# A change to a kernel

A Trainium2 kernel in raw Bass. Each change is traced through the code before it is run; then its result is given, and at the end why.

## The inputs

From the reference program:

~~~python
kernel_name = 'mk_adaln_attn_ffn_d1_seqx_r8_28af5c'
~~~

The reference program's inputs, by name, type and shape:

~~~text
x: float32 [16, 128, 128]
cond_1024: float32 [16, 128]
L0_cond_gate_w: float32 [384, 4]
L0_cond_gate_b: float32 [4]
L0_cond_time_w: float32 [128, 8]
L0_cond_time_b: float32 [8]
L0_cond_ew1: float32 [4, 128, 512]
L0_cond_eb1: float32 [4, 512]
L0_cond_ew2: float32 [4, 512, 128]
L0_cond_eb2: float32 [4, 128]
L0_cond_sw1: float32 [128, 512]
L0_cond_sb1: float32 [512]
L0_cond_sw2: float32 [512, 128]
L0_cond_sb2: float32 [128]
L0_attn_in_proj_w: float32 [772, 128]
L0_attn_conv_w: float32 [512, 4]
L0_attn_conv_b: float32 [512]
L0_attn_dt_bias: float32 [4]
L0_attn_A_log: float32 [4]
L0_attn_D: float32 [4]
L0_attn_norm_w: float32 [256]
L0_attn_out_proj_w: float32 [128, 256]
L0_cond2_weight_matrix: float32 [256, 128]
L0_cond2_W_proj: float32 [128, 128]
L0_cond2_b_proj: float32 [128]
L0_ffn_w1: float32 [512, 128]
L0_ffn_b1: float32 [512]
L0_ffn_w2: float32 [128, 512]
L0_ffn_b2: float32 [128]
~~~

## The kernel

This version passes the check below. Parts that the changes do not touch are left out, as marked.

~~~python
import concourse.bass as bass
from concourse import mybir
from contextlib import ExitStack
class Order:
    def __init__(self, eng, sem):
        self.eng, self.sem, self.count, self.turn, self.per = eng, sem, 0, None, 0
    def step(self, ins):
        self.count += 1
        ins.then_inc(self.sem, 1)
        return self.count
    def wait(self, mark=None):
        mark = self.count if mark is None else mark
        self.eng.wait_ge(self.sem, mark if self.turn is None else self.turn * self.per + mark)
    def link(self, ins):
        self.step(ins)
        self.wait()
    def enter(self, turn, per):
        self.turn, self.per, self.first = turn, per, self.count
    def leave(self, turns):
        assert self.count - self.first == self.per, (self.count - self.first, self.per)
        self.turn, self.count = None, self.first + turns * self.per
class Stage:
    def __init__(self, eng, sem, per):
        self.eng, self.sem, self.per, self.base, self.n = eng, sem, per, None, per
    def group(self, g):
        assert self.n == self.per, (self.n, self.per)
        self.base, self.n = g * self.per, 0
    def step(self, ins):
        self.n += 1
        ins.then_inc(self.sem, 1)
        return self.n
    def wait(self, mark=None):
        self.eng.wait_ge(self.sem, self.base + (self.n if mark is None else mark))
    def link(self, ins):
        self.step(ins)
        self.wait()
def build(nc, x, cond, gate_w, gate_b, time_w, time_b, ew1, eb1, ew2, eb2, sw1, sb1, sw2, sb2,
# ... lines 38 to 42 left out
    ALU = mybir.AluOpType
    ACT = mybir.ActivationFunctionType
    AX = mybir.AxisListType
    P = 128
    B, L, DM = x.shape
    E = gate_w.shape[1]
    H = sw1.shape[1]
    HC = H // P
    DI = out_w.shape[1]
    JI = DI // P
    NH = dt_bias.shape[0]
    HD = DI // NH
    CD = conv_w.shape[0]
    JC = CD // P
    KW = conv_w.shape[1]
    F = f_w1.shape[0]
    FC = F // P
    GB = 4
    NG = B // GB
    GT = GB * L
    L3 = L // 3
    EPS = 1e-5
    MAGIC = 1.5 * 2.0 ** 23
    K = 2
    U = GB * K
    XS, WS, CS, IS = 8.0, 1024.0, 8.0, 64.0
    ctx = ExitStack()
    with ctx:
        def sb(name, shape, dt=f32):
            return ctx.enter_context(nc.sbuf_tensor(name, shape, dt))
        def sem(name):
            return ctx.enter_context(nc.semaphore(name))
        bank = [ctx.enter_context(nc.psum_tensor(f"bank{i}", [P, 512], f32)) for i in range(8)]
# ... lines 76 to 83 left out
        up_nat = sb("up_nat", [P, E + 1, H])
        up_hi = sb("up_hi", [P, (E + 1) * H], f16)
        up_lo = sb("up_lo", [P, (E + 1) * H], f16)
# ... lines 87 to 89 left out
        rows = sb("rows", [27, P])
        cols = sb("cols", [P, 27])
        C_SB1, C_CB, C_PB, C_NW, C_COND, C_END = 0, 4, 8, 9, 11, 27
        gate_w_sb = sb("gate_w_sb", [P, 3, E])
        gate_b_sb = sb("gate_b_sb", [B, E])
        time_w_sb = sb("time_w_sb", [P, 2 * E])
        time_b_sb = sb("time_b_sb", [B, 2 * E])
# ... lines 97 to 110 left out
        proj_sb = sb("proj_sb", [P, P])
# ... lines 112 to 129 left out
        thirds = sb("thirds", [P, B, 3])
# ... lines 131 to 174 left out
        u_T = sb("u_T", [P, B])
        uw = sb("uw", [B, P])
        uw_rest = sb("uw_rest", [B, 2, P])
        uw_parts = sb("uw_parts", [P, 3, P], bf16)
# ... lines 179 to 196 left out
        h_pre = ffn_work[:, 0, :].rearrange("p (b f) -> p b f", f=F)
        h_act = ffn_work[:, 1, :].rearrange("p (b f) -> p b f", f=F)
        q2_f = ffn_work[:, 3, :].rearrange("p (b f) -> p b f", f=F)
        halves = hid[:, :, :].rearrange("p u n -> p (u n)").bitcast(bf16).rearrange("p (k b f) -> p k b f", k=2, f=F)
        q2, q2_T = halves[:, 0], halves[:, 1]
        y_out = sb("y_out", [P, GB, DM])
        names = """bias_in down_s_in downs_in ident_ready
            shared_in experts_in rows_in gate_in in_in mix_in ffn_in out_sent
            v_order a_order p_order consts
            x_T_psum x_hi_ready x_lo_ready cols_psum cols_ready agg_psum agg_ready silu_ready gate_psum gl_ready
            prob_exp spread_ready sent_psum sent_ready gate_T_psum gate_T_ready slot_bias_psum slot_bias_ready
            w_slot_ready w_mask_T_ready up_hi_ready up_lo_ready
            up_s_done up_done pre_done gelu_s_done gelu_done down_s_done down_done y_s_copied y_added
# ... lines 210 to 220 left out
        ROWS = 5
        def col(c, n=1):
            return cols[:, c:c + n]
        def in_part(k):
            return slice(0, TAP0) if k is None else bass.ds(TAP0 + k * CD, CD)
        def grp(t, g):
            return t[:, bass.ds(g * GB, GB), :].rearrange("p b d -> p (b d)")
        block = ctx.enter_context(nc.Block())
        @block.sync
        def _(sp):
            for g in range(NG):
                sp.dma_start(x_tok[:, g * GB:(g + 1) * GB, :],
                             x[g * GB:(g + 1) * GB, :, :].rearrange("b t d -> t b d")).then_inc(x_in[g], 16)
            sp.dma_start(up_nat[:, E, :], sw1).then_inc(s["shared_in"], 16)
            sp.dma_start(up_nat[:, 0:E, :], ew1.rearrange("e d h -> d e h")).then_inc(s["experts_in"], 16)
            sp.dma_start(down[:, E * H:].rearrange("p (c d) -> p c d", d=DM),
                         sw2.rearrange("(c p) d -> p c d", p=P)).then_inc(s["down_s_in"], 16)
            sp.dma_start(down[:, 0:E * H].rearrange("p (c d) -> p c d", d=DM),
                         ew2.rearrange("e (c p) d -> p (e c) d", p=P)).then_inc(s["downs_in"], 16)
            for dst, src in ((eb1_rows[:, :], eb1), (b2_rows[0:E, :], eb2),
                             (b2_rows[E:E + 1, :], sb2.rearrange("(c p) -> c p", p=P))):
                sp.dma_start(dst, src).then_inc(s["bias_in"], 16)
            for dst, src in ((in_nat[:, :, :], in_w[0:6 * P, :].rearrange("(c p) d -> p c d", p=P)),
                             (in_nat_dt[:, :], in_w[6 * P:6 * P + NH, :]),
                             (conv_w_sb[:, :, :], conv_w.rearrange("(c p) k -> p c k", p=P)),
                             (dt_bias_sb[:, :], dt_bias.partition_broadcast(P)),
                             (A_sb[:, :], A_log.partition_broadcast(P)),
                             (D_all[:, :], D.partition_broadcast(P)),
                             (out_nat[:, :], out_w)):
                sp.dma_start(dst, src).then_inc(s["in_in"], 16)
            for dst, src in ((w1_nat[:, :, :], f_w1.rearrange("(c p) d -> p c d", p=P)), (w2_nat[:, :], f_w2),
                             (b1_sb[:, :], f_b1.partition_broadcast(P)), (b2_sb[:, :], f_b2.partition_broadcast(P))):
                sp.dma_start(dst, src).then_inc(s["ffn_in"], 16)
            sp.sem_inc(s["out_sent"], 16)
            with sp.Fori(0, NG) as g:
                sp.wait_ge(s["y_out_ready"], g + 2)
                sp.dma_start(out[bass.ds(g * GB, GB), :, :].rearrange("b t d -> t b d"),
                             y_out[:, :, :]).then_inc(s["out_sent"], 16)
            sp.wait_ge(s["out_sent"], 16 * (NG + 1))
        @block.gpsimd
        def _(pool):
            order = Order(pool, s["p_order"])
            order.link(pool.memset(ident[:, :], 0.0))
            order.link(pool.affine_select(out=ident[:, :], in_=ident[:, :], compare_op=ALU.not_equal, fill=1.0,
                                          base=0, pattern=[[-1, P]], channel_multiplier=1))
            pool.sem_inc(s["ident_ready"], 1)
            small = ((cond, C_COND), (sb1.rearrange("(c p) -> c p", p=P), C_SB1),
                     (conv_b.rearrange("(c p) -> c p", p=P), C_CB), (proj_b.rearrange("(c p) -> c p", p=P), C_PB),
                     (norm_w.rearrange("(c p) -> c p", p=P), C_NW))
            for src, c in small:
                pool.dma_start(rows[c:c + src.shape[0], :], src).then_inc(s["rows_in"], 16)
            assert len(small) == ROWS
            for dst, src in ((mix_sb[:, :, :], mix_w.rearrange("(k p) c -> p k c", p=P)), (proj_sb[:, :], proj_w)):
                pool.dma_start(dst, src).then_inc(s["mix_in"], 16)
            order.step(pool.memset(mask[:, :], 1.0))
            order.step(pool.memset(part[:, :], 1.0))
            order.step(pool.memset(lower[:, :, :], 1.0))
            order.step(pool.memset(ones[:, :], 1.0))
# ... lines 279 to 299 left out
            pool.sem_inc(s["consts"], 1)
            def bias_weights(g):
                pool.tensor_tensor(w_mask_T[:, :, :], w_T[:, bass.ds(g * GB, GB)].unsqueeze(2).broadcast_to([E + 1, GB, L]),
                                   mask_T[:, :].unsqueeze(1).broadcast_to([E + 1, GB, L]), ALU.mult)\
                    .then_inc(s["w_mask_T_ready"], 1)
            def residual(g):
                pool.wait_ge(s["y_added"], (g + 2) * GB)
                pool.tensor_tensor(grp(res, g), c_grp[:, :, :].rearrange("p b d -> p (b d)"), grp(x_tok, g), ALU.add)\
                    .then_inc(s["res_ready"], 1)
            def times_tap(k):
                pool.tensor_tensor(in_tap[:, :, :], in_nat[:, JI:, :],
                                   conv_w_sb[:, :, bass.ds(k, 1)].broadcast_to([P, JC, DM]), ALU.mult)\
                    .then_inc(s["in_tap_ready"], 1)
            pool.wait_ge(s["gate_T_ready"], 1)
            bias_weights(0)
            pool.wait_ge(s["in_in"], 16 * 7)
            times_tap(0)
            pool.wait_ge(s["wmean_ready"], 1)
            for k, (nat, q) in enumerate(((w1_nat[:, :, :].rearrange("p c d -> p (c d)"),
                                           w1_q[:, :, :].rearrange("p c d -> p (c d)")),
                                          (w2_nat[:, :], w2_q[:, :]))):
                order.link(pool.tensor_scalar(wtmp[:, k, :], nat, wscale[:, k:k + 1], MAGIC, ALU.mult, ALU.add))
                order.link(pool.tensor_scalar(wtmp[:, k, :], wtmp[:, k, :], MAGIC, 1.0, ALU.subtract, ALU.min))
                pool.tensor_scalar(q, wtmp[:, k, :], -1.0, None, ALU.max).then_inc(s["w_q_ready"], 1)
            with pool.Fori(0, NG - 1) as g:
                pool.wait_ge(s["down_s_done"], g + 1)
                bias_weights(g + 1)
                residual(g)
                pool.wait_ge(s["in_psum"], g + 2)
                times_tap(g + 1)
            residual(NG - 1)
            pool.wait_ge(s["out_ready"], 1)
            def times_D(g):
                pool.wait_ge(s["xbc_ready"], g * JC + JI)
                pool.wait_ge(s["y_g_ready"], (g + 1) * JI)
                pool.tensor_tensor(xD[:, :, :], xbc[:, 0:JI, :], D_col[:, :].unsqueeze(2).broadcast_to([P, JI, GT]),
                                   ALU.mult).then_inc(s["xD_ready"], 1)
            def norm_power(g):
                pool.wait_ge(s["ms_ready"], g + 1)
                pool.tensor_tensor(y_r[:, :], y_ms[:, :], minus_half[:, :], ALU.pow).then_inc(s["yr_ready"], 1)
            def add_b2(g):
                pool.wait_ge(s["r_grp_ready"], (g + 1) * GB)
                pool.tensor_tensor(res[:, bass.ds(g * GB, GB), :], r_grp[:, :, :],
                                   b2_sb[:, :].unsqueeze(1).broadcast_to([P, GB, DM]), ALU.add)\
                    .then_inc(s["res_b2_ready"], 1)
            def quant_power(g, k):
                pool.wait_ge(s[f"ms{k + 1}"], g + 1)
                pool.tensor_tensor(rr[:, k, :], ms[:, k, :], minus_half[:, :], ALU.pow)\
                    .then_inc(s[f"rr{k + 1}"], 1)
            def pool_turn(i, ssm=True, ffn=True):
                if ffn:
                    quant_power(i - 1, 0)
                if ssm:
                    times_D(i)
                    norm_power(i)
                if ffn:
                    quant_power(i - 1, 1)
                if ssm:
                    add_b2(i)
            pool.sem_inc(s["xD_ready"], 1)
            pool.sem_inc(s["res_b2_ready"], 1)
            pool_turn(0, ffn=False)
            with pool.Fori(1, NG) as i:
                pool_turn(i)
            pool_turn(NG, ssm=False)
        @block.scalar
        def _(act):
            for dst, src in ((gate_w_sb[:, :, :], gate_w.rearrange("(j p) e -> p j e", p=P)),
                             (gate_b_sb[:, :], gate_b.partition_broadcast(B)),
                             (time_w_sb[:, :], time_w),
                             (time_b_sb[:, :], time_b.partition_broadcast(B))):
                act.dma_start(dst, src).then_inc(s["gate_in"], 16)
            for g in range(NG):
                act.wait_ge(s["x_T_psum"], g + 1)
                act.activation(x_hi[:, g * GT:(g + 1) * GT], bank[g][:, :], ACT.Copy, scale=XS)\
                    .then_inc(s["x_hi_ready"], 1)
            act.wait_ge(s["cols_ready"], 1)
            act.activation(cond_silu[:, :], col(C_COND, B), ACT.Silu).then_inc(s["silu_ready"], 1)
            act.wait_ge(s["shared_in"], 16)
            act.activation(up_hi[:, E * H:], up_nat[:, E, :], ACT.Copy, scale=WS).then_inc(s["up_hi_ready"], 1)
            act.wait_ge(s["gl_ready"], 1)
            act.activation(prob[:, :], gl[:, :], ACT.Exp, bias=gmax[:, 0:1], accum_out=gsum[:, 0:1])\
                .then_inc(s["prob_exp"], 1)
            act.wait_ge(s["u_psum"], 1)
            act.activation(u_T[:, :], bank[3][:, 0:B], ACT.Gelu, bias=col(C_PB)).then_inc(s["u_ready"], 1)
            act.wait_ge(s["experts_in"], 16)
            for e in range(E):
                act.activation(up_hi[:, e * H:(e + 1) * H], up_nat[:, e, :], ACT.Copy, scale=WS)\
                    .then_inc(s["up_hi_ready"], 1)
            act.sem_inc(s["gelu_done"], 2)
            act.sem_inc(s["y_s_copied"], 1)
            def shared_gelu(g, c):
                act.wait_ge(s["up_s_done"], g * HC + c + 1)
                act.activation(hid_s[:, c, :], bank[c % 3][:, :], ACT.Gelu_apprx_tanh, bias=col(C_SB1 + c),
                               scale=1.0 / (XS * WS)).then_inc(s["gelu_s_done"], 1)
            def slot_gelu(g, u):
                act.wait_ge(s["pre_done"], g * U + u + 1)
                act.wait_ge(s["down_done"], g * U + u + 1)
                act.activation(hid[:, u % 4, :], pre[:, u % 2, :], ACT.Gelu_apprx_tanh).then_inc(s["gelu_done"], 1)
            def copy_shared(g, first):
                act.wait_ge(s["down_s_done"], g + 1)
                if not first:
                    act.wait_ge(s["c_T_psum"], g)
                    act.wait_ge(s["res_ready"], g)
                act.copy(c_grp[:, :, :].rearrange("p b d -> p (b d)"), bank[3][:, :]).then_inc(s["y_s_copied"], 1)
            def first_parts(g):
                act.wait_ge(s["c_T_psum"], g + 1)
                act.activation(c_hi[:, bass.ds(g * GT, GT)], bank[6][:, :], ACT.Copy, scale=CS)\
                    .then_inc(s["c_hi_ready"], 1)
            def in_first(k, n):
                act.wait_ge(s["in_psum"], n)
                at = in_part(k)
                act.activation(in_hi[:, at], bank[7][:, 0:TAP0 if k is None else CD], ACT.Copy, scale=IS)\
                    .then_inc(s["in_hi_ready"], 1)
# ... lines 414 to 450 left out
            def silu_x(g, j):
                act.wait_ge(s["xbc_psum"], g * JC + j + 1)
                if j < JI:
                    act.wait_ge(s["xs_T_psum"], (g + 1) * 2)
                    act.wait_ge(s["xD_ready"], g + 1)
                else:
                    act.wait_ge(s["g_psum"], g + 1)
                act.activation(xbc[:, j, :], bank[j % 2][:, :], ACT.Silu, bias=col(C_CB + j),
                               scale=1.0 / (CS * IS)).then_inc(s["xbc_ready"], 1)
            def silu_z(g, j):
                act.wait_ge(s["z_psum"], g * JI + j + 1)
                act.wait_ge(s["y_g_ready"], (g + 1) * JI)
                act.activation(z_act[:, j, :], bank[j][:, :], ACT.Silu, scale=1.0 / (CS * IS)).then_inc(s["z_ready"], 1)
            def squares(g):
                for j in range(JI):
                    act.wait_ge(s["y_g_ready"], (g + 1) * JI + j + 1)
                    act.activation(y_sq[:, j, :], y_g[:, j, :], ACT.Square).then_inc(s["y_sq_ready"], 1)
            def copy_r_T(g):
                act.wait_ge(s["rT_psum"], g + 1)
                act.copy(r_T[:, :], bank[2][:, :]).then_inc(s["rT_ready"], 1)
            def copy_e(g):
                act.wait_ge(s["e_psum"], g + 1)
                act.copy(grp(e_all, g), bank[3][:, :]).then_inc(s["e_ready"], 1)
            def squares_1(g):
                act.wait_ge(s["e_ready"], g + 2)
                for b in range(GB):
                    act.activation(sq_scr[:, b, 0:DM], e_all[:, bass.ds(g * GB + b, 1), :].rearrange("p b d -> p (b d)"),
                                   ACT.Square, accum_out=ssq[:, 0, b:b + 1]).then_inc(s["ssq1"], 1)
            def copy_q1_T(g):
                act.wait_ge(s["q1T_psum"], g + 1)
                act.copy(q1_T[:, :], bank[7][:, 0:GT // 2].bitcast(bf16)).then_inc(s["q1T_ready"], 1)
            def gelu(g, b):
                act.wait_ge(s["h_pre_ready"], g * GB + b + 1)
                act.activation(h_act[:, b, :], h_pre[:, b, :], ACT.Gelu).then_inc(s["h_act_ready"], 1)
            def squares_2(g, b):
                act.wait_ge(s["h_act_ready"], g * GB + b + 1)
                act.activation(sq_scr[:, b, :], h_act[:, b, :], ACT.Square,
                               accum_out=ssq[:, 1, b:b + 1]).then_inc(s["ssq2"], 1)
            def copy_q2_T(g, b):
                act.wait_ge(s["q2T_psum"], g * GB + b + 1)
                act.copy(q2_T[:, b, :], bank[5 + b % 2][:, 0:F // 2].bitcast(bf16)).then_inc(s["q2T_ready"], 1)
# ... lines 492 to 534 left out
        def _(dve):
            order = Order(dve, s["v_order"])
            v, link = nc.vector, order.link
            def exact_parts(whole, rest, parts, n):
                for k in range(3):
                    link(v.tensor_copy(parts[0:n, k, :], whole))
                    if k < 2:
                        link(v.tensor_tensor(rest[0:n, k, :], whole, parts[0:n, k, :], ALU.subtract))
                        whole = rest[0:n, k, :]
            for g in range(NG):
                dve.wait_ge(s["x_hi_ready"], g + 1)
                at = slice(g * GT, (g + 1) * GT)
                v.scalar_tensor_tensor(out=x_lo[:, at], in0=bank[g][:, :], scalar=XS, in1=x_hi[:, at],
                                       op0=ALU.mult, op1=ALU.subtract).then_inc(s["x_lo_ready"], 1)
                tokens = bank[g][:, :].rearrange("p (b t) -> p b t", t=L)
                order.step(v.tensor_reduce(thirds[:, g * GB:(g + 1) * GB, 0:2],
                                           tokens[:, :, 0:2 * L3].rearrange("p b (r t) -> p b r t", t=L3), AX.X, ALU.add))
                order.step(v.tensor_reduce(thirds[:, g * GB:(g + 1) * GB, 2:3], tokens[:, :, 2 * L3:], AX.X, ALU.add))
            order.wait()
            order.step(v.tensor_tensor(agg[:, 1, :], thirds[:, :, 0], thirds[:, :, 2], ALU.add))
            link(v.tensor_tensor(agg[:, 2, :], thirds[:, :, 1], thirds[:, :, 2], ALU.add))
            order.link(v.tensor_tensor(agg[:, 0, :], agg[:, 2, :], thirds[:, :, 0], ALU.add))
            order.step(v.tensor_scalar(agg[:, 0, :], agg[:, 0, :], 1.0 / L, None, ALU.mult))
            link(v.tensor_scalar(agg[:, 1:3, :], agg[:, 1:3, :], 1.0 / (L - L3), None, ALU.mult))
            dve.sem_inc(s["agg_ready"], 1)
            dve.wait_ge(s["cols_psum"], 1)
            v.tensor_copy(cols[:, :], bank[6][:, 0:C_END]).then_inc(s["cols_ready"], 1)
            dve.wait_ge(s["gate_in"], 64)
            dve.wait_ge(s["gate_psum"], 1)
            order.step(v.tensor_tensor(mod[:, :], bank[7][0:B, 16:16 + 2 * E], time_b_sb[:, :], ALU.add))
            link(v.tensor_tensor(gl[:, :], bank[7][0:B, 32:32 + E], gate_b_sb[:, :], ALU.add))
            link(v.scalar_tensor_tensor(out=gl[:, :], in0=mod[:, 0:E], scalar=1.0, in1=gl[:, :],
                                        op0=ALU.add, op1=ALU.mult))
            link(v.tensor_tensor(gl[:, :], gl[:, :], mod[:, E:2 * E], ALU.add))
            v.tensor_reduce(gmax[:, :], gl[:, :], AX.X, ALU.max, negate=True).then_inc(s["gl_ready"], 1)
            dve.wait_ge(s["prob_exp"], 1)
            link(v.reciprocal(gsum[:, :], gsum[:, :]))
# ... lines 572 to 608 left out
            dve.wait_ge(s["gate_T_psum"], 1)
            order.step(v.tensor_copy(pick_T[:, :, :].rearrange("e k b -> e (k b)"), bank[6][0:E, 0:K * B]))
            order.step(v.tensor_copy(w_T[:, :], bank[6][0:E + 1, 64:64 + B]))
            order.step(v.tensor_copy(mask_T[:, :], bank[6][0:E + 1, 128:256]))
            order.wait()
            dve.sem_inc(s["gate_T_ready"], 1)
            def up_second(e, n):
                dve.wait_ge(s["up_hi_ready"], n)
                v.scalar_tensor_tensor(out=up_lo[:, e * H:(e + 1) * H], in0=up_nat[:, e, :], scalar=WS,
                                       in1=up_hi[:, e * H:(e + 1) * H], op0=ALU.mult, op1=ALU.subtract)\
                    .then_inc(s["up_lo_ready"], 1)
            up_second(E, 1)
            dve.wait_ge(s["uw_psum"], 1)
            link(v.tensor_copy(uw[:, :], bank[3][0:B, 0:P]))
            dve.sem_inc(s["uw_ready"], 1)
            exact_parts(uw[:, :], uw_rest, uw_parts, B)
            for e in range(E):
                up_second(e, e + 2)
            dve.wait_ge(s["slot_bias_psum"], 1)
            link(v.tensor_copy(slot_bias[:, :, :, :].rearrange("p b k c -> p c k b"),
                               bank[7][:, 0:HC * K * B].rearrange("p (c k b) -> p c k b", k=K, b=B)))
            dve.sem_inc(s["slot_bias_ready"], 1)
            dve.sem_inc(s["c_lo_ready"], 1)
            dve.sem_inc(s["y_added"], GB)
            def slot_pre(g, u):
                dve.wait_ge(s["up_done"], g * U + u + 1)
                dve.wait_ge(s["gelu_done"], g * U + u + 1)
                bias = slot_bias[:, :, :, :].rearrange("p b k c -> p (b k) c")[:, bass.ds(g * U + u, 1), :]
                v.scalar_tensor_tensor(out=pre[:, u % 2, :].rearrange("p (c t) -> p c t", t=L),
                                       in0=bank[(u + 1) % 3][:, :].rearrange("p (c t) -> p c t", t=L),
                                       scalar=1.0 / (XS * WS),
                                       in1=bias.rearrange("p o c -> p (o c)").unsqueeze(2).broadcast_to([P, HC, L]),
                                       op0=ALU.mult, op1=ALU.add).then_inc(s["pre_done"], 1)
            def add_slots(g):
                dve.wait_ge(s["y_s_copied"], g + 2)
                dve.wait_ge(s["down_done"], 4 + (g + 1) * U)
                marks = []
                for k in range(K):
                    for b in range(GB):
                        if k:
                            dve.wait_ge(s["v_order"], v0 + g * GB + b + 1)
                        w = w_slot[:, bass.ds(g * GB + b, 1), k]
                        ins = v.scalar_tensor_tensor(out=c_grp[:, b, :], in0=bank[4 + k][:, b * DM:(b + 1) * DM],
                                                     scalar=w, in1=c_grp[:, b, :], op0=ALU.mult, op1=ALU.add)
                        ins.then_inc(s["y_added"] if k else s["v_order"], 1)
            def second_parts(g):
                dve.wait_ge(s["c_hi_ready"], g + 1)
                v.scalar_tensor_tensor(out=c_lo[:, bass.ds(g * GT, GT)], in0=bank[6][:, :], scalar=CS,
                                       in1=c_hi[:, bass.ds(g * GT, GT)], op0=ALU.mult, op1=ALU.subtract)\
                    .then_inc(s["c_lo_ready"], 1)
            def in_second(k, n):
                dve.wait_ge(s["in_hi_ready"], n)
                at = in_part(k)
                v.scalar_tensor_tensor(out=in_lo[:, at], in0=bank[7][:, 0:TAP0 if k is None else CD], scalar=IS,
                                       in1=in_hi[:, at], op0=ALU.mult, op1=ALU.subtract).then_inc(s["in_ready"], 1)
            def vector_group(g, more):
                for u in range(2, U):
                    slot_pre(g, u)
                if more:
                    slot_pre(g + 1, 0)
                    slot_pre(g + 1, 1)
                add_slots(g)
                in_second(g, g + 2)
                second_parts(g)
            slot_pre(0, 0)
            slot_pre(0, 1)
            in_second(None, 1)
            dve.wait_ge(s["out_psum"], 1)
# ... lines 677 to 720 left out
            def x_times_dt(g):
                for m in range(2):
                    dve.wait_ge(s["xs_T_psum"], g * 2 + 2 + m + 1)
                    dtb = dt_all[:, bass.ds(g * GB + 2 * m, 2), :].rearrange("p b h -> p (b h)")
                    v.tensor_tensor(x_dt[:, 2 * m:2 * m + 2, :].rearrange("p b (h q) -> p (b h) q", q=HD),
                                    bank[2 + m][:, :].rearrange("p (m q) -> p m q", q=HD),
                                    dtb.unsqueeze(2).broadcast_to([P, 2 * NH, HD]),
                                    ALU.mult).then_inc(s["x_dt_ready"], 1)
            def scan(g, b):
                dve.wait_ge(s["bc_psum"], g * GB + b + 1)
                if b >= 2:
                    dve.wait_ge(s["mix_ready"], g * GB + b - 1)
                v.tensor_tensor_scan(out=decay[:, b % 2, :], data0=bank[5 + b % 2][:, :],
                                     data1=ident4[:, :, :].rearrange("p h t -> p (h t)"), initial=0.0,
                                     op0=ALU.mult, op1=ALU.add).then_inc(s["scan_done"], 1)
# ... lines 736 to 756 left out
            def mean_square(g):
                dve.wait_ge(s["ss_psum"], g + 1)
                v.tensor_scalar(y_ms[:, :], bank[7][:, 0:GB], 1.0 / DI, EPS, ALU.mult, ALU.add)\
                    .then_inc(s["ms_ready"], 1)
            def add_residual(g):
                dve.wait_ge(s["yr_ready"], g + 1)
                dve.wait_ge(s["res_b2_ready"], g + 1)
                for b in range(GB):
                    v.scalar_tensor_tensor(out=r_grp[:, b, :], in0=bank[4][:, b * DM:(b + 1) * DM],
                                           scalar=y_r[:, b:b + 1],
                                           in1=res[:, bass.ds(g * GB + b, 1), :].rearrange("p b d -> p (b d)"),
                                           op0=ALU.mult, op1=ALU.add).then_inc(s["r_grp_ready"], 1)
            def largest_1(g):
                own_c.group(g)
                dve.wait_ge(s["e_ready"], g + 2)
                own_c.step(v.tensor_reduce(amax[:, 0, :], e_all[:, bass.ds(g * GB, GB), :], AX.X, ALU.max,
                                           apply_absolute_value=True))
            def mean_squares(g, k):
                dve.wait_ge(s[f"ssq{k + 1}"], (g + 1) * GB)
                v.tensor_scalar(ms[:, k, :], ssq[:, k, :], 1.0 / (DM, F)[k], EPS, ALU.mult, ALU.add)\
                    .then_inc(s[f"ms{k + 1}"], 1)
# ... lines 778 to 788 left out
            def round_1(g):
                for b in range(GB):
                    own_c.step(v.tensor_scalar(q1_f[:, b * DM:(b + 1) * DM],
                                               e_all[:, bass.ds(g * GB + b, 1), :].rearrange("p b d -> p (b d)"),
                                               qm[:, 0, b:b + 1], MAGIC, ALU.mult, ALU.add))
                own_c.wait()
                v.tensor_scalar(q1[:, :], q1_f[:, :], MAGIC, None, ALU.subtract).then_inc(s["q1_ready"], 1)
            def scale_h(g, b):
                dve.wait_ge(s["h_psum"], g * GB + b + 1)
                v.scalar_tensor_tensor(out=h_pre[:, b, :], in0=bank[5 + b % 2][:, :], scalar=qk[:, 0, b:b + 1],
                                       in1=b1_sb[:, :], op0=ALU.mult, op1=ALU.add).then_inc(s["h_pre_ready"], 1)
            def largest_2(g, b):
                dve.wait_ge(s["h_act_ready"], g * GB + b + 1)
                own_c.step(v.tensor_reduce(amax[:, 1, b:b + 1], h_act[:, b, :], AX.X, ALU.max,
                                           apply_absolute_value=True))
# ... lines 804 to 866 left out
        def _(pe):
            mm, tr = pe.matmul, pe.transpose
            pe.wait_ge(s["ident_ready"], 1)
            for g in range(NG):
                pe.wait_ge(x_in[g], 16)
                for b in range(GB):
                    ins = tr(bank[g][:, b * L:(b + 1) * L], x_tok[:, g * GB + b, :], ident[:, :])
                ins.then_inc(s["x_T_psum"], 1)
            pe.wait_ge(s["rows_in"], 16 * ROWS)
            tr(bank[6][:, 0:C_END], rows[:, :], ident[0:C_END, 0:C_END]).then_inc(s["cols_psum"], 1)
            pe.wait_ge(s["silu_ready"], 1)
            pe.wait_ge(s["gate_in"], 64)
            mm(bank[7][0:B, 16:16 + 2 * E], cond_silu[:, :], time_w_sb[:, :], start=True, stop=True)
            pe.wait_ge(s["agg_ready"], 1)
            for j in range(3):
                ins = mm(bank[7][0:B, 32:32 + E], agg[:, j, :], gate_w_sb[:, j, :], start=(j == 0), stop=(j == 2))
            ins.then_inc(s["gate_psum"], 1)
            pe.wait_ge(s["mix_in"], 32)
            mm(bank[3][:, 0:B], proj_sb[:, :], col(C_COND, B), start=True, stop=True).then_inc(s["u_psum"], 1)
            def three(dst, w_hi, w_lo, m_hi, m_lo):
                mm(dst, w_hi, m_hi, start=True, stop=False)
                mm(dst, w_hi, m_lo, start=False, stop=False)
                return mm(dst, w_lo, m_hi, start=False, stop=True)
            def shared_up(g, c, first=False):
                if c == 3:
                    pe.wait_ge(s["gelu_s_done"], g * HC + 1)
                elif not first:
                    pe.wait_ge(s["pre_done"], g * U - 2 + c)
                w = slice(E * H + c * P, E * H + (c + 1) * P)
                at = bass.ds(g * GT, GT)
                three(bank[c % 3][:, :], up_hi[:, w], up_lo[:, w], x_hi[:, at], x_lo[:, at])\
                    .then_inc(s["up_s_done"], 1)
            def shared_down(g):
                pe.wait_ge(s["y_s_copied"], g + 1)
                pe.wait_ge(s["gelu_s_done"], (g + 1) * HC)
                pe.wait_ge(s["w_mask_T_ready"], g + 1)
                for b in range(GB):
                    dst = bank[3][:, b * DM:(b + 1) * DM]
                    mm(dst, w_mask_T[:, b, :], b2_rows[:, :], start=True, stop=False)
                    for c in range(HC):
                        ins = mm(dst, hid_s[:, c, b * L:(b + 1) * L], down[:, E * H + c * DM:E * H + (c + 1) * DM],
                                 start=False, stop=(c == HC - 1))
                ins.then_inc(s["down_s_done"], 1)
            def slot_up(g, u, e_at):
                if u < 3:
# ... lines 912 to 920 left out
            def slot_down(g, u, e_at):
                if u < K:
                    pe.wait_ge(s["y_added"], (g + 1) * GB)
                pe.wait_ge(s["gelu_done"], 2 + g * U + u + 1)
                b, k = divmod(u, K)
                for c in range(HC):
                    ins = mm(bank[4 + k][:, b * DM:(b + 1) * DM], hid[:, u % 4, c * L:(c + 1) * L],
                             down[:, bass.ds(e_at + c * DM, DM)], start=(c == 0), stop=(c == HC - 1))
                ins.then_inc(s["down_done"], 1)
            def transpose_c(g):
                pe.wait_ge(s["y_added"], (g + 2) * GB)
                pe.wait_ge(s["c_lo_ready"], g + 1)
                for b in range(GB):
                    ins = tr(bank[6][:, b * L:(b + 1) * L], c_grp[:, b, :], ident[:, :])
                ins.then_inc(s["c_T_psum"], 1)
            def slot_experts(first, n):
                _, values = nc.values_load_multi_w_load_instructions(
                    offset[0:1, bass.ds(first, n)], engines=(mybir.EngineType.PE,), min_val=0, max_val=(E - 1) * H,
                    skip_runtime_bounds_check_because="the gate keeps the offsets within the weights")
                return values
            pe.wait_ge(s["spread_ready"], 1)
            mm(bank[4][:, 0:B * (K * E + K)], ones[0:B, :], spread[:, :, :].rearrange("k b e -> k (b e)"),
               start=True, stop=True).then_inc(s["sent_psum"], 1)
            pe.wait_ge(s["cols_ready"], 1)
            for k in range(K):
                tr(bank[6][0:E, k * B:(k + 1) * B], pick[:, k, :], ident[0:B, 0:B])
            tr(bank[6][0:E + 1, 64:64 + B], w_all[:, :], ident[0:B, 0:B])
            tr(bank[6][0:E + 1, 128:256], mask[:, :], ident[:, :]).then_inc(s["gate_T_psum"], 1)
            pe.wait_ge(s["gate_T_ready"], 1)
            pe.wait_ge(s["bias_in"], 48)
            for c in range(HC):
                ins = mm(bank[7][:, c * K * B:(c + 1) * K * B], eb1_rows[:, c * P:(c + 1) * P],
                         pick_T[:, :, :].rearrange("e k b -> e (k b)"), start=True, stop=True)
            ins.then_inc(s["slot_bias_psum"], 1)
            pe.wait_ge(s["u_ready"], 1)
            mm(bank[3][0:B, 0:P], u_T[:, :], mix_sb[:, 0, :], start=True, stop=True).then_inc(s["uw_psum"], 1)
            pe.sem_inc(s["down_done"], 4)
            pe.wait_ge(s["x_lo_ready"], NG)
            pe.wait_ge(s["up_lo_ready"], 1)
            for c in range(HC):
                shared_up(0, c, True)
            pe.wait_ge(s["sent_ready"], 1)
            pe.wait_ge(s["up_lo_ready"], E + 1)
            e_at = slot_experts(0, K)
            slot_up(0, 0, e_at[0])
            slot_up(0, 1, e_at[1])
            pe.wait_ge(s["in_in"], 16 * 7)
            pe.wait_ge(s["slot_bias_ready"], 1)
            for j in range(JI):
                tr(bank[7][:, j * P:(j + 1) * P], in_nat[:, j, :], ident[:, :])
            tr(bank[7][:, DI:DI + NH], in_nat_dt[:, :], ident[0:NH, 0:NH]).then_inc(s["in_psum"], 1)
            for j in range(JI):
                ins = tr(bank[6][:, j * P:(j + 1) * P], out_nat[:, j * P:(j + 1) * P], ident[:, :])
            ins.then_inc(s["out_psum"], 1)
            pe.wait_ge(s["uw_ready"], 1)
            pe.wait_ge(s["down_s_in"], 16)
            shared_down(0)
            pe.wait_ge(s["in_ready"], 1)
            pe.wait_ge(s["abs_done"], 2)
            mm(bank[7][:, 0:2], ones[:, :], wsum[:, :], start=True, stop=True).then_inc(s["sum_psum"], 1)
            pe.wait_ge(s["out_ready"], 1)
            pe.wait_ge(s["wmean_ready"], 1)
            pe.wait_ge(s["downs_in"], 16)
            def transpose_tap(g):
                pe.wait_ge(s["in_tap_ready"], g + 1)
                pe.wait_ge(s["in_ready"], g + 1)
                for c in range(JC):
                    ins = tr(bank[7][:, c * P:(c + 1) * P], in_tap[:, c, :], ident[:, :])
                ins.then_inc(s["in_psum"], 1)
# ... lines 990 to 1042 left out
            def z_proj(g, j):
                pe.wait_ge(s["xbc_ready"], g * JC + 2 + j + 1)
                w, at = slice(j * P, (j + 1) * P), bass.ds(g * GT, GT)
                three(bank[j][:, :], in_hi[:, w], in_lo[:, w], c_hi[:, at], c_lo[:, at]).then_inc(s["z_psum"], 1)
            def transpose_x(g):
                pe.wait_ge(s["xbc_ready"], g * JC + JI)
                pe.wait_ge(s["e_ready"], g + 1)
                for b in range(GB):
                    for j in range(JI):
                        ins = tr(bank[2 + b // 2][:, (b % 2 * JI + j) * P:(b % 2 * JI + j + 1) * P],
                                 xbc[:, j, b * L:(b + 1) * L], ident[:, :])
                    if b % 2:
                        ins.then_inc(s["xs_T_psum"], 1)
            def c_dot_b(g):
                pe.wait_ge(s["xbc_ready"], (g + 1) * JC)
                for b in range(GB):
                    ins = mm(bank[4][:, b * L:(b + 1) * L], xbc[:, JI, b * L:(b + 1) * L],
                             xbc[:, JI + 1, b * L:(b + 1) * L], start=True, stop=True)
                ins.then_inc(s["g_psum"], 1)
            def spread_decays(g, b):
                if b >= 2:
                    pe.wait_ge(s["scan_done"], g * GB + b - 1)
                for h in range(NH):
                    for k in range(3):
                        ins = mm(bank[5 + b % 2][:, h * L:(h + 1) * L],
                                 dA_parts[:, k, bass.ds((g * GB + b) * NH + h, 1)].broadcast_to([P, P]), identb[:, :],
                                 start=(k == 0), stop=(k == 2))
                ins.then_inc(s["bc_psum"], 1)
            def heads(g, b):
                pe.wait_ge(s["mix_ready"], g * GB + b + 1)
                pe.wait_ge(s["x_dt_ready"], g * 2 + 2)
                for h in range(NH):
                    lo = h % 2 * HD
                    ins = mm(bank[2 + h // 2][lo:lo + HD, b * L:(b + 1) * L], x_dt[:, b, h * HD:(h + 1) * HD],
                             mixer[:, b % 2, h * L:(h + 1) * L], start=True, stop=True)
                ins.then_inc(s["y_psum"], 1)
            def out_proj(g):
                pe.wait_ge(s["y_g_ready"], (g + 2) * JI)
                for b in range(GB):
                    for j in range(JI):
                        mm(bank[4][:, b * DM:(b + 1) * DM], y_g[:, j, b * L:(b + 1) * L], out_T[:, j, :],
                           start=(j == 0), stop=(j == JI - 1))
            def sum_squares(g):
                pe.wait_ge(s["y_sq_ready"], (g + 1) * JI)
                for b in range(GB):
                    for j in range(JI):
                        ins = mm(bank[7][:, b:b + 1], y_sq[:, j, b * L:(b + 1) * L], ones[:, 0:1],
                                 start=(j == 0), stop=(j == JI - 1))
                ins.then_inc(s["ss_psum"], 1)
            def transpose_r(g):
                pe.wait_ge(s["r_grp_ready"], (g + 1) * GB)
                for b in range(GB):
                    ins = tr(bank[2][:, b * L:(b + 1) * L], r_grp[:, b, :], ident[:, :])
                ins.then_inc(s["rT_psum"], 1)
            def mix_product(g):
                pe.wait_ge(s["rT_ready"], g + 1)
                for b in range(GB):
                    dst = bank[3][:, b * P:(b + 1) * P]
                    for k in range(3):
                        mm(dst, identb[:, bass.ds(g * GB + b, 1)].broadcast_to([P, P]), uw_parts[:, k, :],
                           start=(k == 0), stop=False)
                    ins = mm(dst, r_T[:, b * L:(b + 1) * L], mix_sb[:, 1, :], start=False, stop=True)
                ins.then_inc(s["e_psum"], 1)
            def transpose_q1(g):
                pe.wait_ge(s["q1_ready"], g + 1)
                pe.wait_ge(s["y_out_ready"], g + 1)
                for b in range(GB):
                    ins = tr(bank[7][:, b * L // 2:(b + 1) * L // 2].bitcast(bf16), q1[:, b * DM:(b + 1) * DM],
                             identb[:, :])
                ins.then_inc(s["q1T_psum"], 1)
            def ffn_up(g, b):
                pe.wait_ge(s["q1T_ready"], g + 1)
                if b >= 2:
                    pe.wait_ge(s["h_pre_ready"], g * GB + b - 1)
                mm(bank[5 + b % 2][:, :], q1_T[:, b * L:(b + 1) * L], w1_qT[:, :], start=True, stop=True)\
                    .then_inc(s["h_psum"], 1)
            def transpose_q2(g, b):
                pe.wait_ge(s["q2_ready"], g * GB + b + 1)
                if b >= 2:
                    pe.wait_ge(s["q2T_ready"], g * GB + b - 1)
                for c in range(FC):
                    ins = tr(bank[5 + b % 2][:, c * L // 2:(c + 1) * L // 2].bitcast(bf16),
                             q2[:, b, c * P:(c + 1) * P], identb[:, :])
                ins.then_inc(s["q2T_psum"], 1)
            def ffn_down(g):
                for b in range(GB):
                    pe.wait_ge(s["q2T_ready"], g * GB + b + 1)
                    for c in range(FC):
                        ins = mm(bank[7][:, b * DM:(b + 1) * DM], q2_T[:, b, c * L:(c + 1) * L], w2_qT[:, c, :],
                                 start=(c == 0), stop=(c == FC - 1))
                ins.then_inc(s["o_psum"], 1)
# ... lines 1134 to 1194 left out
_INS = ["x", "cond_1024", "L0_cond_gate_w", "L0_cond_gate_b", "L0_cond_time_w", "L0_cond_time_b", "L0_cond_ew1",
# ... lines 1196 to 1199 left out
def kernel(**inputs):
# ... lines 1201 to 1206 left out
    for name in _INS:
        a = _np.ascontiguousarray(inputs[name])
        arrays[f"in_{name}"] = a
        args.append(nc.dram_tensor(f"in_{name}", a.shape, _mybir.dt.from_np(a.dtype), kind="ExternalInput").ap())
    args.append(nc.dram_tensor("out_dram", inputs["x"].shape, _mybir.dt.float32, kind="ExternalOutput").ap())
# ... lines 1212 to 1215 left out
~~~

## The check

Each version is built for the chip and then run in the instruction-level simulator with its race detector on. The run must end, and the outputs must be finite and agree with the reference within bounds. A version can fail by a data race, a semaphore race, a deadlock, NaN or inf, wrong values, a read of memory that it has not written, or a refusal by the build. The simulator fills memory that was never written with NaN and refuses most reads of bytes that still belong to an earlier tile.

## Change 1, to the kernel above

~~~diff
--- before.py
+++ after.py
@@ -200,7 +200,7 @@
         halves = hid[:, :, :].rearrange("p u n -> p (u n)").bitcast(bf16).rearrange("p (k b f) -> p k b f", k=2, f=F)
         q2, q2_T = halves[:, 0], halves[:, 1]
         y_out = sb("y_out", [P, GB, DM])
-        names = """bias_in down_s_in downs_in ident_ready
+        names = """thirds_ready bias_in down_s_in downs_in ident_ready
             shared_in experts_in rows_in gate_in in_in mix_in ffn_in out_sent
             v_order a_order p_order consts
             x_T_psum x_hi_ready x_lo_ready cols_psum cols_ready agg_psum agg_ready silu_ready gate_psum gl_ready
@@ -264,12 +264,11 @@
             order.link(pool.affine_select(out=ident[:, :], in_=ident[:, :], compare_op=ALU.not_equal, fill=1.0,
                                           base=0, pattern=[[-1, P]], channel_multiplier=1))
             pool.sem_inc(s["ident_ready"], 1)
-            small = ((cond, C_COND), (sb1.rearrange("(c p) -> c p", p=P), C_SB1),
-                     (conv_b.rearrange("(c p) -> c p", p=P), C_CB), (proj_b.rearrange("(c p) -> c p", p=P), C_PB),
-                     (norm_w.rearrange("(c p) -> c p", p=P), C_NW))
-            for src, c in small:
-                pool.dma_start(rows[c:c + src.shape[0], :], src).then_inc(s["rows_in"], 16)
-            assert len(small) == ROWS
+            for dst, src in ((gate_w_sb[:, :, :], gate_w.rearrange("(j p) e -> p j e", p=P)),
+                             (gate_b_sb[:, :], gate_b.partition_broadcast(B)),
+                             (time_w_sb[:, :], time_w),
+                             (time_b_sb[:, :], time_b.partition_broadcast(B))):
+                pool.dma_start(dst, src).then_inc(s["gate_in"], 16)
             for dst, src in ((mix_sb[:, :, :], mix_w.rearrange("(k p) c -> p k c", p=P)), (proj_sb[:, :], proj_w)):
                 pool.dma_start(dst, src).then_inc(s["mix_in"], 16)
             order.step(pool.memset(mask[:, :], 1.0))
@@ -314,6 +313,12 @@
             bias_weights(0)
             pool.wait_ge(s["in_in"], 16 * 7)
             times_tap(0)
+            with pool.Fori(0, NG - 1) as g:
+                pool.wait_ge(s["down_s_done"], g + 1)
+                bias_weights(g + 1)
+                residual(g)
+                pool.wait_ge(s["in_psum"], g + 2)
+                times_tap(g + 1)
             pool.wait_ge(s["wmean_ready"], 1)
             for k, (nat, q) in enumerate(((w1_nat[:, :, :].rearrange("p c d -> p (c d)"),
                                            w1_q[:, :, :].rearrange("p c d -> p (c d)")),
@@ -321,12 +326,6 @@
                 order.link(pool.tensor_scalar(wtmp[:, k, :], nat, wscale[:, k:k + 1], MAGIC, ALU.mult, ALU.add))
                 order.link(pool.tensor_scalar(wtmp[:, k, :], wtmp[:, k, :], MAGIC, 1.0, ALU.subtract, ALU.min))
                 pool.tensor_scalar(q, wtmp[:, k, :], -1.0, None, ALU.max).then_inc(s["w_q_ready"], 1)
-            with pool.Fori(0, NG - 1) as g:
-                pool.wait_ge(s["down_s_done"], g + 1)
-                bias_weights(g + 1)
-                residual(g)
-                pool.wait_ge(s["in_psum"], g + 2)
-                times_tap(g + 1)
             residual(NG - 1)
             pool.wait_ge(s["out_ready"], 1)
             def times_D(g):
@@ -364,13 +363,14 @@
             pool_turn(NG, ssm=False)
         @block.scalar
         def _(act):
-            for dst, src in ((gate_w_sb[:, :, :], gate_w.rearrange("(j p) e -> p j e", p=P)),
-                             (gate_b_sb[:, :], gate_b.partition_broadcast(B)),
-                             (time_w_sb[:, :], time_w),
-                             (time_b_sb[:, :], time_b.partition_broadcast(B))):
-                act.dma_start(dst, src).then_inc(s["gate_in"], 16)
+            small = ((cond, C_COND), (sb1.rearrange("(c p) -> c p", p=P), C_SB1),
+                     (conv_b.rearrange("(c p) -> c p", p=P), C_CB), (proj_b.rearrange("(c p) -> c p", p=P), C_PB),
+                     (norm_w.rearrange("(c p) -> c p", p=P), C_NW))
+            for src, c in small:
+                act.dma_start(rows[c:c + src.shape[0], :], src).then_inc(s["rows_in"], 16)
+            assert len(small) == ROWS
             for g in range(NG):
-                act.wait_ge(s["x_T_psum"], g + 1)
+                act.wait_ge(s["thirds_ready"], g + 1)
                 act.activation(x_hi[:, g * GT:(g + 1) * GT], bank[g][:, :], ACT.Copy, scale=XS)\
                     .then_inc(s["x_hi_ready"], 1)
             act.wait_ge(s["cols_ready"], 1)
@@ -541,15 +541,24 @@
                     if k < 2:
                         link(v.tensor_tensor(rest[0:n, k, :], whole, parts[0:n, k, :], ALU.subtract))
                         whole = rest[0:n, k, :]
-            for g in range(NG):
+            def x_second(g):
                 dve.wait_ge(s["x_hi_ready"], g + 1)
                 at = slice(g * GT, (g + 1) * GT)
                 v.scalar_tensor_tensor(out=x_lo[:, at], in0=bank[g][:, :], scalar=XS, in1=x_hi[:, at],
                                        op0=ALU.mult, op1=ALU.subtract).then_inc(s["x_lo_ready"], 1)
+            def up_second(e, n):
+                dve.wait_ge(s["up_hi_ready"], n)
+                v.scalar_tensor_tensor(out=up_lo[:, e * H:(e + 1) * H], in0=up_nat[:, e, :], scalar=WS,
+                                       in1=up_hi[:, e * H:(e + 1) * H], op0=ALU.mult, op1=ALU.subtract)\
+                    .then_inc(s["up_lo_ready"], 1)
+            for g in range(NG):
+                dve.wait_ge(s["x_T_psum"], g + 1)
                 tokens = bank[g][:, :].rearrange("p (b t) -> p b t", t=L)
                 order.step(v.tensor_reduce(thirds[:, g * GB:(g + 1) * GB, 0:2],
                                            tokens[:, :, 0:2 * L3].rearrange("p b (r t) -> p b r t", t=L3), AX.X, ALU.add))
-                order.step(v.tensor_reduce(thirds[:, g * GB:(g + 1) * GB, 2:3], tokens[:, :, 2 * L3:], AX.X, ALU.add))
+                v.tensor_reduce(thirds[:, g * GB:(g + 1) * GB, 2:3], tokens[:, :, 2 * L3:], AX.X, ALU.add)\
+                    .then_inc(s["thirds_ready"], 1)
+            dve.wait_ge(s["thirds_ready"], NG)
             order.wait()
             order.step(v.tensor_tensor(agg[:, 1, :], thirds[:, :, 0], thirds[:, :, 2], ALU.add))
             link(v.tensor_tensor(agg[:, 2, :], thirds[:, :, 1], thirds[:, :, 2], ALU.add))
@@ -559,6 +568,9 @@
             dve.sem_inc(s["agg_ready"], 1)
             dve.wait_ge(s["cols_psum"], 1)
             v.tensor_copy(cols[:, :], bank[6][:, 0:C_END]).then_inc(s["cols_ready"], 1)
+            for g in range(NG):
+                x_second(g)
+            up_second(E, 1)
             dve.wait_ge(s["gate_in"], 64)
             dve.wait_ge(s["gate_psum"], 1)
             order.step(v.tensor_tensor(mod[:, :], bank[7][0:B, 16:16 + 2 * E], time_b_sb[:, :], ALU.add))
@@ -612,22 +624,16 @@
             order.step(v.tensor_copy(mask_T[:, :], bank[6][0:E + 1, 128:256]))
             order.wait()
             dve.sem_inc(s["gate_T_ready"], 1)
-            def up_second(e, n):
-                dve.wait_ge(s["up_hi_ready"], n)
-                v.scalar_tensor_tensor(out=up_lo[:, e * H:(e + 1) * H], in0=up_nat[:, e, :], scalar=WS,
-                                       in1=up_hi[:, e * H:(e + 1) * H], op0=ALU.mult, op1=ALU.subtract)\
-                    .then_inc(s["up_lo_ready"], 1)
-            up_second(E, 1)
-            dve.wait_ge(s["uw_psum"], 1)
-            link(v.tensor_copy(uw[:, :], bank[3][0:B, 0:P]))
-            dve.sem_inc(s["uw_ready"], 1)
-            exact_parts(uw[:, :], uw_rest, uw_parts, B)
             for e in range(E):
                 up_second(e, e + 2)
             dve.wait_ge(s["slot_bias_psum"], 1)
             link(v.tensor_copy(slot_bias[:, :, :, :].rearrange("p b k c -> p c k b"),
                                bank[7][:, 0:HC * K * B].rearrange("p (c k b) -> p c k b", k=K, b=B)))
             dve.sem_inc(s["slot_bias_ready"], 1)
+            dve.wait_ge(s["uw_psum"], 1)
+            link(v.tensor_copy(uw[:, :], bank[3][0:B, 0:P]))
+            dve.sem_inc(s["uw_ready"], 1)
+            exact_parts(uw[:, :], uw_rest, uw_parts, B)
             dve.sem_inc(s["c_lo_ready"], 1)
             dve.sem_inc(s["y_added"], GB)
             def slot_pre(g, u):
@@ -641,9 +647,8 @@
                                        op0=ALU.mult, op1=ALU.add).then_inc(s["pre_done"], 1)
             def add_slots(g):
                 dve.wait_ge(s["y_s_copied"], g + 2)
-                dve.wait_ge(s["down_done"], 4 + (g + 1) * U)
-                marks = []
                 for k in range(K):
+                    dve.wait_ge(s["down_done"], 4 + (g + 1) * U - K + k + 1)
                     for b in range(GB):
                         if k:
                             dve.wait_ge(s["v_order"], v0 + g * GB + b + 1)
@@ -664,10 +669,10 @@
             def vector_group(g, more):
                 for u in range(2, U):
                     slot_pre(g, u)
+                add_slots(g)
                 if more:
                     slot_pre(g + 1, 0)
                     slot_pre(g + 1, 1)
-                add_slots(g)
                 in_second(g, g + 2)
                 second_parts(g)
             slot_pre(0, 0)
@@ -938,6 +943,10 @@
                     offset[0:1, bass.ds(first, n)], engines=(mybir.EngineType.PE,), min_val=0, max_val=(E - 1) * H,
                     skip_runtime_bounds_check_because="the gate keeps the offsets within the weights")
                 return values
+            pe.wait_ge(s["x_lo_ready"], NG)
+            pe.wait_ge(s["up_lo_ready"], 1)
+            for c in range(HC):
+                shared_up(0, c, True)
             pe.wait_ge(s["spread_ready"], 1)
             mm(bank[4][:, 0:B * (K * E + K)], ones[0:B, :], spread[:, :, :].rearrange("k b e -> k (b e)"),
                start=True, stop=True).then_inc(s["sent_psum"], 1)
@@ -955,10 +964,6 @@
             pe.wait_ge(s["u_ready"], 1)
             mm(bank[3][0:B, 0:P], u_T[:, :], mix_sb[:, 0, :], start=True, stop=True).then_inc(s["uw_psum"], 1)
             pe.sem_inc(s["down_done"], 4)
-            pe.wait_ge(s["x_lo_ready"], NG)
-            pe.wait_ge(s["up_lo_ready"], 1)
-            for c in range(HC):
-                shared_up(0, c, True)
             pe.wait_ge(s["sent_ready"], 1)
             pe.wait_ge(s["up_lo_ready"], E + 1)
             e_at = slot_experts(0, K)
~~~

### Trace

1. The hunks in diff order.
   - Names: adds the semaphore `thirds_ready`.
   - Pool: issues the four `gate_in` loads instead of the five `rows_in` loads.
   - Pool: the `Fori(0, NG - 1)` loop (`bias_weights`, `residual`, `times_tap`) moves ahead of `wmean_ready` and the `w_q` work.
   - Act: issues the `rows_in` loads, and `x_hi` now waits on `thirds_ready`, not `x_T_psum`.
   - DVE: the thirds reductions read `bank[g]` first. `x_second` (reads `bank[g]`, `x_hi`; writes `x_lo`) comes after `agg_ready` and `cols_ready`, followed by `up_second(E, 1)`.
   - DVE: the `uw` copy from `bank[3]` and `exact_parts` move after `slot_bias_ready`.
   - DVE: `add_slots` waits on `down_done` per k, and runs before `slot_pre(g + 1, 0)` and `slot_pre(g + 1, 1)`.
   - PE: `shared_up(0, c)` on banks 0 to 2 moves ahead of `spread_ready`.

2. Sizes. `C_COND, C_END` = 11, 27, so B = 16. GB = 4 gives NG = 4. `C_SB1, C_CB` = 0, 4, so HC = 4. GT is 512, so each `bank[g]` for g = 0..3 is a full 2 KiB bank of transposed x.

3. DMA swap. Gate loads: 4 × 16 = 64, and both PE and DVE wait `gate_in` for 64. Row loads: 5 × 16 = 80, and PE waits `16 * ROWS` = 80. No load casts, and the Trainium skill permits plain loads from either queue. Each destination keeps its bytes and its consumer waits. This closes.

4. `thirds_ready`. DVE waits `x_T_psum` g+1, then issues both reductions of `bank[g]`; the second increments `thirds_ready`. Act waits g+1 and reads `bank[g]` for `x_hi`.
   - Do DVE and Act read one bank at once? For g = 0, DVE goes on to bank 1 while Act reads bank 0, and for g = 3 DVE is finished with its reductions of bank 3. The Trainium skill states the VectorE queue is strict FIFO.
   - Before `agg`, DVE waits `thirds_ready` 4 and `order.wait()` for the first reductions. All of `thirds` is therefore written. This closes.

5. `x_second`. It waits `x_hi_ready` g+1, so Act's read is over when DVE reads the same bank. `x_lo` is complete before the early `shared_up`, because PE waits `x_lo_ready` 4. Banks 0, 1 and 2 are first overwritten by `shared_up(0, 0..2)`, behind that wait. They close.

6. Bank 3 has a different next writer. Does anything hold PE's `mm(bank[3][:, 0:B], proj_sb[:, :], col(C_COND, B), ...)` back until `x_second(3)` has read `bank[3][:, :]`?
   - PE's waits up to that matmul are `ident_ready` 1, `x_in`, `rows_in` 80, `silu_ready` 1, `gate_in` 64, `agg_ready` 1 and `mix_in` 32.
   - `silu_ready` follows Act's Silu, which waits `cols_ready`. It covers the thirds, the four `x_hi` copies (earlier on Act's FIFO queue) and the DVE copy of `cols`.
   - `agg_ready` follows the thirds and `agg` operations.
   - `gate_in` and `mix_in` are loads.
   - DVE's new order is: `agg_ready`, copy of `cols` with `cols_ready`, then `x_second(0)`, `(1)`, `(2)`, `(3)`. None of PE's waits lies after any of these four.

7. Before the change, the loop held `x_lo` of g = 3 ahead of the `agg` operations on DVE, so `agg_ready` carried bank 3's last read to PE. Moving the read removes that edge, and no new wait replaces it. `pe.wait_ge(s["x_lo_ready"], NG)` exists, but it stands after the bank 3 matmul in PE's program.

8. By hand, at g = 3: DVE signals `cols_ready` and must then run three whole-bank passes of 512 columns before reading bank 3. Meanwhile Act performs one small Silu on [128, 16], and PE performs the time matmul and three gate matmuls of few columns. With `mix_in` at 32, PE writes bank 3 columns 0..15 with `start=True`. That write can precede or overlap DVE's read of all 512 columns. If it precedes, `x_lo` columns 1536..1551 hold projection data minus `x_hi`. If it overlaps, it is a same-bank access by two engines, which the Trainium skill's PSUM page names as a hardware collision. Either way the two accesses are unordered.

9. Could the other direction order them, with DVE unable to begin `x_second(3)` until the matmul is done? `x_second(3)` waits `x_hi_ready` 4 only, and Act's `x_hi` comes before any wait on `u_psum`. No edge exists in either direction.

10. Early `shared_up(0, 3)` waits `gelu_s_done` 1. Act needs `gl_ready`, `u_psum` and `experts_in` before its gelus.
   - `gl_ready` needs `gate_psum`, issued earlier on PE, and `up_second(E, 1)`, which needs `up_hi_ready` 1. Act reaches that from `cols_ready` and `shared_in`, both earlier.
   - `u_psum` is also issued earlier.
   - No cycle shows in printed lines; the order of Act's group body is left out.

11. `uw` move. PE issues `uw_psum` without needing `uw_ready`, and waits `slot_bias_ready` later. `shared_down(0)` waits `uw_ready` before overwriting bank 3. DVE meets `slot_bias_psum` and then `uw_psum`, both issued by PE first. This closes.

12. `add_slots` counts, g = 0: k = 0 waits 4 + 8 − 2 + 1 = 11, the completion of slot u = 6, the last into bank 4. k = 1 waits 12, the completion of u = 7 into bank 5. At g = 3 the values are 35 and 36, again the last two slots. PE writes bank 5 while DVE reads bank 4, which are separate banks. This closes. The later `slot_pre(g + 1, 0)` depends on `slot_up` and `tensor_group`, partly left out.

13. Pool loop move. Its waits on `down_s_done`, `y_added` and `in_psum` need the group loops. Whether any engine waits `w_q_ready` before those loops is in left-out lines, so nothing is settled there.

14. Weighing. The bank 3 pair of steps 6 to 9 is complete in printed code: a PE write and a DVE read of the same bytes with no ordering path, early in the run. The hidden questions of steps 12 and 13 come later and are only possible. The expected first failure is a data race on `bank[3]` between the projection matmul and `x_second(3)`; wrong values would be its consequence.

Verdict before the run: it fails with a data race (chance of passing: 4 in 100).

### Result

The version failed with a data race.

~~~text
PsumBankConflict: PSUM bank conflict (core 0): PE WRITE(bank3) and the earlier DVE READ(bank3) both use PSUM bank 3, partitions 0-31, and nothing orders them: the earlier instruction is DVE instruction #18 and engine PE is only synchronized with DVE instructions through #14.
Prior Instruction I-701 : DVE TensorScalarPtr wait:S[x_hi_ready]>=4 out=[dt.float16@x_lo_set+1536:[[2048, 128], [1, 512]]] in=[dt.float32@bank3_set:[[512, 128], [1, 512]], 8, dt.float16@x_hi_set+1536:[[2048, 128], [1, 512]]] op0=AluOpType.mult reverse0=False op1=AluOpType.subtract reverse1=False apply_transpose=False is_tensor_scalar_addr=False is_scalar_tensor_tensor=True is_tensor_tensor_scan=False negate_second_output=False  update:S[x_lo_ready]++1
Current Instruction I-1491 :  PE Matmult wait:S[mix_in]>=32 out=[dt.float32@bank3_set:[[512, 128], [1, 16]]] in=[dt.float32@cols_set+11:[[27, 128], [1, 16]], dt.float32@proj_sb_set:[[128, 128], [1, 128]]] start_tensor_calc=True stop_tensor_calc=True tile_size=(128, 128) tile_position=(0, 0)  update:S[u_psum]++1
~~~

## Trying a fix

Steps 6 to 9 found it. DVE instruction #18 is `x_second(3)`, I-701; #14, as far as PE is synchronized, is the `cols` copy. PE's I-1491, which waits `mix_in` and raises `u_psum`, lacks an `x_lo_ready` wait of 4 before its bank 3 write.

~~~diff
--- before.py
+++ after.py
@@ -888,4 +888,5 @@
             ins.then_inc(s["gate_psum"], 1)
             pe.wait_ge(s["mix_in"], 32)
+            pe.wait_ge(s["x_lo_ready"], NG)
             mm(bank[3][:, 0:B], proj_sb[:, :], col(C_COND, B), start=True, stop=True).then_inc(s["u_psum"], 1)
             def three(dst, w_hi, w_lo, m_hi, m_lo):
~~~

`x_lo_ready` reaches 4 only when `x_second(3)` has read bank 3, so the projection matmul follows that read. The wait adds no cycle: the four passes need only `x_hi_ready` and the earlier `cols_psum`, not `u_psum`. No count changes. The remaining risk lies in left-out group bodies: Act's order around `add_slots` and `slot_pre(g + 1, 0)`, and the users of `w_q_ready` and `wtmp` after the moved Pool loop. That leaves a pass likely, not certain. Chance of passing: 76 in 100.

The patched version passed the check.

The run confirms that the one wait removes the conflict and that the rest of the change passes beside it; no hunk was tested alone, and the patched version was not run on a chip. The patch cures the fault and gives up the projection's overlap with `x_second`. Moving the matmul directly behind the existing `pe.wait_ge(s["x_lo_ready"], NG)`, before the `shared_up` loop, would give the same order on PE without a second wait, since only function definitions stand between the two places. The forecast's "need only" leaves out DVE's earlier waits on `x_T_psum` and `thirds_ready`, which add no cycle.

## Why change 1 failed

A TensorE write and a VectorE read of one PSUM bank and quadrant need a semaphore order between them; the rule comes from the Trainium skill's PSUM page and the race detector enforces it. Before the change, the g = 3 read stood ahead of `agg_ready` in DVE's program, and PE waited on that.

Run on a chip, the unpatched version could give wrong results. Overlapping accesses there collide and can corrupt data, and an early write would replace x columns.

The trace in hindsight. The forecast before the first run was right. Step 6 decided it by listing PE's waits before the bank 3 matmul and finding none after `x_second(3)`; steps 7 and 9 hold as well. Steps 10, 12 and 13 left doubts resting partly on left-out lines. The patched version keeps the early `shared_up`, the `add_slots` reordering and the moved Pool loop, so the simulator found no deadlock or race in them together.

To carry over. When a PSUM read is moved later on its engine, find the next access by another engine to the same bank and quadrant, for every bank in the loop, and check that a chain of waits orders that access after the read's new place.
